# A change to a kernel

A Trainium2 kernel in raw Bass. Each change is traced through the code before it is run; then its result is given, and at the end why.

## The inputs

From the reference program:

~~~python
kernel_name = 'mk_vit_tower_cls_d1_tok_img512_r4_f68a9a'
~~~

The reference program's inputs, by name, type and shape:

~~~text
x: float32 [8, 32, 32, 29]
cls_tok: float32 [1, 1, 128]
L0_tok_W: float32 [29, 128]
L0_attn_qkv_w: float32 [384, 128]
L0_attn_qkv_b: float32 [384]
L0_attn_out_w: float32 [128, 128]
L0_attn_out_b: float32 [128]
L0_ffn_ln1_g: float32 [128]
L0_ffn_ln1_b: float32 [128]
L0_ffn_wq: float32 [128, 128]
L0_ffn_wk: float32 [128, 128]
L0_ffn_wv: float32 [128, 128]
L0_ffn_wo: float32 [128, 128]
L0_ffn_ln2_g: float32 [128]
L0_ffn_ln2_b: float32 [128]
L0_ffn_wr: float32 [128, 64]
L0_ffn_w1: float32 [64, 128, 512]
L0_ffn_b1: float32 [64, 512]
L0_ffn_w2: float32 [64, 512, 128]
L0_ffn_b2: float32 [64, 128]
~~~

## The kernel

This version passes the check below. Parts that the changes do not touch are left out, as marked.

~~~python
from contextlib import ExitStack
import numpy as np
import concourse.bass as bass
from concourse import mybir
ALU = mybir.AluOpType
ACT = mybir.ActivationFunctionType
AX_X = mybir.AxisListType.X
F32 = mybir.dt.float32
F32R = mybir.dt.float32r
BF16 = mybir.dt.bfloat16
I32 = mybir.dt.int32
U32 = mybir.dt.uint32
P = 128
D = 128
H = 8
C = D // H
B = 8
S = 1024
NC = S // P
NT = NC + 1
F_IN = 29
E = 64
F = 512
FC = F // P
TOPK = 2
CAP = 2 * (B * (S + 1) * TOPK // E)
SLOTS = E * CAP
SC = CAP // P
EPS = 1e-5
# ... lines 30 to 32 left out
OUT_OF_BOUNDS = float(1 << 20)
# ... lines 34 to 36 left out
ROW = D + 4
TOK = NT * P
TOT = B * TOK
# ... lines 40 to 56 left out
FINISH = ("tv7", "ct0", "ct1", "oc", "o0", "o1")
# ... lines 58 to 60 left out
ROUTE = ("xa", "xb", "xc", "lga", "lgb", "posa", "posb")
# ... lines 62 to 75 left out
CYCLE = [turns(k, True, True) for k in range(4)]
# ... lines 77 to 79 left out
    def __init__(self, pair, k, prev=True, nxt=True, done=False):
        self.start = False
        self.done = done
        self.pair, self.k, self.prev, self.nxt = pair, k, prev, nxt
        self.n = 4 * pair + k
        self.names = CYCLE[k] if prev and nxt else LAST if prev else FIRST
        before = sum(len(c) for c in CYCLE)
# ... lines 87 to 90 left out
    def turn(self, name):
        return self.base + self.names.index(name)
class Outside(Slot):
    def __init__(self, n):
        self.n, self.start = n, n < 0
        self.names = PROLOGUE if n < 0 else TAIL
        self.base = 0 if n < 0 else Slot(B // 2 - 1, 3).base + len(LAST)
        self.pair, self.k = (0, -1) if n < 0 else (B // 2, 0)
        self.prev, self.nxt = n >= 0, n < 0
def build(nc, x, cls_tok, pe, tokW, wq1, wk1, wv1, bq1, bk1, bv1, wo1, bo1,
          ln1g, ln1b, wq2, wk2, wv2, wo2, ln2g, ln2b, wr, w1, b1, w2, b2,
          ident_d, headmask_d, headmaskT_d, lower_d, iota_d, valid_d, token_d, out):
    ctx = ExitStack()
    with ctx:
        def sb(name, shape, dt=F32):
            return ctx.enter_context(nc.sbuf_tensor(name, shape, dt))
        def psum(name, shape):
            return ctx.enter_context(nc.psum_tensor(name, shape, F32))
        def sem(name):
            return ctx.enter_context(nc.semaphore(name))
# ... lines 111 to 113 left out
        ident = sb("ident", [P, P])
        headmask = sb("headmask", [P, H])
        headmaskT = sb("headmaskT", [P, P])
        lower = sb("lower", [P, P], BF16)
        ones_bf = sb("ones_bf", [P, P], BF16)
        ones_f = sb("ones_f", [P, 1])
        iota1 = sb("iota1", [P, E])
        valid = sb("valid", [P, NT])
# ... lines 122 to 126 left out
        wo = sb("wo", [P, 2, D])
# ... lines 128 to 133 left out
        g2 = sb("g2", [P, D])
        c2 = sb("c2", [P, D])
        wrt = sb("wrt", [P, E])
        b1t = sb("b1t", [P, FC, E])
        clst = sb("clst", [P, D])
        token = sb("token", [P, NT])
        zero = sb("zero", [P, SC * ROW])
        xT = sb("xT", [F_IN, S])
        hb = sb("hb", [P, 2, NT, D])
        G = sb("G", [P, 2, NT, D])
        N = sb("N", [P, NT, D])
        st = sb("st", [P, NT, 6])
        sm = sb("sm", [P, 8, NT])
# ... lines 147 to 164 left out
        avs = sb("avs", [P, 2, 256])
        U = sb("U", [P, 2, NC, H, C])
        Ux = sb("Ux", [P, NC, C + 1])
        rden = sb("rden", [P, NC])
        Ut = sb("Ut", [P, NC, H, C + 1])
        clc = sb("clc", [P, 2])
        ctxT = sb("ctxT", [P, NT, P])
        csc = sb("csc", [H, 10])
        pc = sb("pc", [H, S])
        pcs = sb("pcs", [P, P])
        pcT = sb("pcT", [P, NC, 32])
        cm = sb("cm", [P, D])
        cmv = sb("cmv", [H, D])
# ... lines 178 to 183 stand in the diff
        e1 = sb("e1", [P, TOPK, NT])
        oh = sb("oh", [P, TOPK, NT, E])
        ohs = sb("ohs", [P, NT, E], BF16)
        run = sb("run", [P, NT + 1, E], BF16)
        pos = sb("pos", [P, NT, E])
        pk = sb("pk", [P, TOPK, NT])
        keep = sb("keep", [P, TOPK, NT])
        rt = sb("rt", [P, 12, NT])
        sidx = sb("sidx", [P, NT, TOPK], U32)
        w1t = [nT[:, 0:4, :].rearrange("p c s -> p (c s)"), nT[:, 4:8, :].rearrange("p c s -> p (c s)")]
        w2t = [ctxT[:, 0:4, :], ctxT[:, 4:8, :]]
        wide = N[:, :, :].rearrange("p c d -> p (c d)")
        xflat = [wide[:, SC * ROW * i:SC * ROW * (i + 1)] for i in range(2)]
        xin = [t.rearrange("p (c r) -> p c r", r=ROW) for t in xflat]
# ... lines 198 to 216 left out
        vtick = sb("vtick", [P, 1])
        consts = sb("consts", [P, 5, NT])
        tick = sb("tick", [P, 1])
# ... lines 220 to 223 left out
        ps = psum("ps", [P, 6, 512])
        psV = psum("psV", [P, 512])
        psX = psum("psX", [P, 512])
        x4 = psX[:, :].rearrange("p (c d) -> p c d", d=D)
        xcol = psX[:, 0:1]
        xhc = psX[:, 0:NC * H]
        xrow = psX[0:1, 0:D]
        xm = psX[0:NC, 0:P]
        xav = psX[:, 0:2 * P]
        names = """const clear minus cls init zeroed attended x
# ... lines 234 to 249 stand in the diff
        def slots(eng, slot):
            slot(Slot(0, 0, prev=False))
            with eng.Fori(0, B // 2 - 1) as r:
                for k in (1, 2, 3):
                    slot(Slot(r, k))
                slot(Slot(r + 1, 0))
            for k in (1, 2, 3):
                slot(Slot(B // 2 - 1, k, nxt=k < 3, done=True))
        def chain(eng, name, links, count):
            seen = [0]
            def link(ins):
                seen[0] += 1
                assert seen[0] <= links
                ins.then_inc(s[name], 1)
                eng.wait_ge(s[name], links * count + seen[0])
            return link
        block = ctx.enter_context(nc.Block())
        @block.sync
        def _(sp):
# ... lines 269 to 305 left out
            def sp_slot(z):
# ... lines 307 to 313 left out
                if z.prev and z.k in (3, 0) and z.nxt:
                    b = 2 * z.pair if z.k == 3 else 2 * z.pair - 1
                    sp.wait_ge(s["res"], b + 1)
                    sp.dma_start(stream[bass.ds(b * NT * P, NT * P), :].rearrange("(c p) d -> p c d", p=P),
                                 G[:, (z.k + 1) % 2, :, :]).then_inc(s["resd%d" % ((z.k + 1) % 2)], 16)
                sp.wait_ge(s["xfree"], z.turn("tm5") + 1)
                maxima_rows(4)
                if z.nxt:
                    for p in range(2):
                        sp.wait_ge(s["p2"], UNITS * z.n + 4 * NC * (p + 1))
                        stack(p, z)
                sp.wait_ge(s["xfree"], z.turn("tm7") + 1)
                maxima_rows(6)
                if z.nxt:
                    sp.wait_ge(s["p2"], UNITS * z.n + 12 * NC)
                    stack(2)
                    spread_class(z.n + 1)
                    sp.wait_ge(s["xfree"], z.turn("tm9") + 1)
# ... lines 332 to 335 left out
            z = Outside(-1)
            sp.wait_ge(s["xfree"], z.turn("k1") + 1)
# ... lines 338 to 341 left out
            sp.wait_ge(s["xfree"], z.turn("tm1") + 1)
            maxima_rows(0)
            slots(sp, sp_slot)
            for i in range(2):
                sp.wait_ge(s["resd%d" % i], 16 * (B // 2 - 1))
            sp.wait_ge(s["p2"], UNITS * 2 * B)
            for b in range(B - 2):
# ... lines 349 to 365 stand in the diff
                    sp.wait_ge(s["yo"], e + 1)
# ... lines 367 to 372 stand in the diff
                for k in range(TOPK):
                    row = k * TOT + b * TOK
                    sp.dma_start(gain[b][k], shares[row:row + TOK, :].rearrange("(p c) d -> p (c d)", p=P)
                                 ).then_inc(s["yl%d" % b], 16)
            for b in range(B):
                sp.wait_ge(s["whole"], b + 1)
                rows = gain[b][0].rearrange("p (c d) -> p c d", d=D)
                sp.dma_start(out[b, 1:S + 1, :].rearrange("(c p) d -> p c d", p=P), rows[:, 1:NT, :]
                             ).then_inc(s["out"], 16)
                sp.dma_start(out[b, 0:1, :], rows[0:1, 0, :]).then_inc(s["out"], 16)
            sp.wait_ge(s["out"], 32 * B)
        @block.tensor
        def _(pe_):
            pe_.wait_ge(s["const"], 16 * CONSTS)
            pe_.wait_ge(s["init"], 3)
            def turn(z, name):
                v = z.turn(name)
                if later(v):
                    pe_.wait_ge(s["xfree"], v)
            def maxima(n, h, c, i):
# ... lines 393 to 395 left out
                if u >= 3 or later(n):
                    pe_.wait_ge(s["p1u"], UNITS * n + (TAKEN_0 + bank_free(u)))
# ... lines 398 to 400 left out
            def turn_maxima(z, n, h, name):
                turn(z, name)
                pe_.wait_ge(s["mr"], n * H + h + 1)
                pe_.transpose(xm, mr[:, h, :].bitcast(F32), ident[:, :]).then_inc(s["xfull"], 1)
# ... lines 405 to 414 left out
            def values(n, w, h, c):
# ... lines 416 to 419 left out
                for j in range(4):
                    mm = pe_.matmul(psV[32 * j:32 * j + 32, 0:256], vt[:, w, c, h, :],
                                    pr[:, t % 4, 256 * j:256 * j + 256], start=(c == 0), stop=(c == NC - 1))
                mm.then_inc(s["av"], 1)
            def turn_values(z, n, h, name):
                turn(z, name)
                pe_.wait_ge(s["avs"], n * H + h + 1)
                pe_.transpose(xav[:, 0:P], avs[:, h % 2, 0:P], ident[:, :])
                pe_.transpose(xav[:, P:2 * P], avs[:, h % 2, P:2 * P], ident[:, :]).then_inc(s["xfull"], 1)
            def prepare(z, name):
# ... lines 430 to 432 left out
                if name in ("e0", "e1"):
# ... lines 434 to 436 left out
                    for c in range(4):
                        mm = pe_.matmul(x4[:, c, :], xT[:, (4 * i + c) * P:(4 * i + c + 1) * P], tokw[:, :],
                                        start=True, stop=True)
                elif name in ("nt0", "nt1"):
                    i = int(name[2])
                    pe_.wait_ge(s["normn"], NT * j + 4 + 4 * i)
                    for c in range(4):
                        mm = pe_.transpose(x4[:, c, :], N[:, 1 + 4 * i + c, :], ident[:, :])
                elif name == "ntc":
                    pe_.wait_ge(s["normn"], NT * j + NT)
                    mm = pe_.transpose(psX[:, 0:P], N[:, 0, :], ident[:, :])
# ... lines 448 to 492 left out
            def finish(z, name):
                a, w = (z.k - 1) % 4 // 2, (z.k - 1) % 2
                turn(z, name)
                if name in ("ct0", "ct1"):
                    i = int(name[2])
                    pe_.wait_ge(s["ctx"], H * z.n)
                    for c in range(4):
                        mm = pe_.transpose(x4[:, c, :], U[:, w, 4 * i + c, :, :].rearrange("p h c -> p (h c)"),
                                           ident[:, :])
                elif name == "oc":
                    mm = pe_.matmul(xrow, clc[:, w:w + 1], wo[:, a, :], start=True, stop=True)
                elif name in ("o0", "o1"):
                    for c in range(4):
                        mm = pe_.matmul(x4[:, c, :], ctxT[:, 1 + 4 * int(name[1]) + c, :], wo[:, a, :],
                                        start=True, stop=True)
                mm.then_inc(s["xfull"], 1)
            def route(z, name):
                b = 2 * z.pair if z.k == 3 else 2 * z.pair - 1
                turn(z, name)
                if name in ("xa", "xb"):
                    if name == "xa":
                        pe_.wait_ge(s["x2"], b + 1)
                    for c in range(4):
                        mm = pe_.transpose(x4[:, c, :], x2[:, (1 if name == "xa" else 5) + c, :], ident[:, :])
                elif name == "xc":
                    mm = pe_.transpose(psX[:, 0:P], x2[:, 0, :], ident[:, :])
                elif name == "lga":
                    for c in range(NC):
                        mm = pe_.matmul(psX[:, c * E:(c + 1) * E], ctxT[:, 1 + c, :], wrt[:, :], start=True, stop=True)
                elif name == "lgb":
                    mm = pe_.matmul(psX[:, 0:E], ctxT[:, 0, :], wrt[:, :], start=True, stop=True)
                elif name in ("posa", "posb"):
                    if name == "posa":
                        pe_.wait_ge(s["oh"], b + 1)
                    for i, c in enumerate(range(1, NT) if name == "posa" else (0,)):
                        o = psX[:, i * E:(i + 1) * E]
                        pe_.matmul(o, lower[:, :], ohs[:, c, :], start=True, stop=False)
                        mm = pe_.matmul(o, ones_bf[:, :], run[:, c, :], start=False, stop=True)
                mm.then_inc(s["xfull"], 1)
            def pe_slot(z):
                n = z.n
                w = z.k % 2
                for h in range(H):
                    for c in range(NC):
# ... lines 537 to 563 left out
                        for name in ROUTE:
                            if name in z.names and t == step(name, z.k):
                                route(z, name)
            z = Outside(-1)
# ... lines 568 to 570 left out
            for h in range(3):
                for c in range(NC):
                    for i in range(2):
                        maxima(0, h, c, i)
                if h < 2:
                    turn_maxima(z, 0, h, "tm%d" % h)
            slots(pe_, pe_slot)
# ... lines 578 to 588 stand in the diff
            pe_.sem_inc(s["yp"], 2)
            def turn_slots(e, g, i):
                pe_.wait_ge(s["xi%d" % i], 16 * g + 16)
                pe_.wait_ge(s["xt"], e + 1)
                for c in range(SC):
                    mm = pe_.transpose(psX[:, c * P:(c + 1) * P], xin[i][:, c, 0:D], ident[:, :])
                mm.then_inc(s["tp"], 1)
            def up(e, g, i):
                pe_.wait_ge(s["xt"], e + 2)
                pe_.wait_ge(s["ws"], e + 3)
                for f in range(FC):
                    pe_.wait_ge(s["gl"], FC * e + f + 1)
                    pe_.matmul(ps[:, f, :], w1h[i][:, f:F:FC], xh[i], start=True, stop=False)
                    pe_.matmul(ps[:, f, :], w1l[i][:, f:F:FC], xh[i], start=False, stop=False)
                    pe_.matmul(ps[:, f, :], w1h[i][:, f:F:FC], xl[i], start=False, stop=True).then_inc(s["hp"], 1)
            def down(e, g, i):
# ... lines 605 to 607 left out
                for c in range(SC):
                    for f in range(FC):
                        mm = pe_.matmul(ps[:, 4 + i, c * P:(c + 1) * P], hid[i][:, f, c * P:(c + 1) * P],
                                        w2t[i][:, f, :], start=(f == 0), stop=(f == FC - 1))
                mm.then_inc(s["yp"], 1)
# ... lines 613 to 626 left out
        def _(act):
# ... lines 628 to 639 left out
            def prepare(z, name):
# ... lines 641 to 655 left out
                if name in ("nt0", "nt1", "ntc"):
# ... lines 657 to 661 left out
                    if a == 0:
                        ins = act.activation(dst, src, ACT.Copy)
# ... lines 664 to 686 left out
            def finish(z, name):
                i = int(name[2])
                act.wait_ge(s["xfull"], z.turn(name) + 1)
                act.activation(ctxT[:, 1 + 4 * i:5 + 4 * i, :].rearrange("p c s -> p (c s)"), psX[:, :], ACT.Identity,
                               bias=bv[:, 0:1] if (z.k - 1) % 4 // 2 == 0 else 0.0).then_inc(s["xfree"], 1)
            def route(z, name):
                b = 2 * z.pair if z.k == 3 else 2 * z.pair - 1
                if name == "rexp":
                    act.wait_ge(s["gd"], b + 1)
                    act.activation(rt[:, 1, :], rt[:, 0, :], ACT.Exp).then_inc(s["ge"], 1)
                    return
                dst, src = {"xa": (ctxT[:, 1:5, :], x4), "xb": (ctxT[:, 5:9, :], x4), "xc": (ctxT[:, 0, :], psX[:, 0:P]),
                            "lga": (lg[:, 1:NT, :], psX[:, :].rearrange("p (c e) -> p c e", e=E)),
                            "lgb": (lg[:, 0, :], psX[:, 0:E]),
                            "posa": (pos[:, 1:NT, :], psX[:, :].rearrange("p (c e) -> p c e", e=E)),
                            "posb": (pos[:, 0, :], psX[:, 0:E])}[name]
                act.wait_ge(s["xfull"], z.turn(name) + 1)
                act.activation(dst, src, ACT.Copy).then_inc(s["xfree"], 1)
            NORM = ("n1", "n2", "n3", "n4", "n5", "n6", "n7", "n8", "n0")
            ACT_PREPARE = NORM + ("nt0", "q0", "k0", "nt1", "q1", "k1", "ntc", "vc", "v0", "v1", "cq0", "cq1", "cexp", "cf")
            ACT_ROUTE = ("xa", "xb", "xc", "lga", "lgb", "rexp", "posa", "posb")
            def act_slot(z):
                n = z.n
                for h in range(H):
                    for c in range(NC):
                        t = NC * h + c
                        for i in range(2):
                            act.wait_ge(s["p2"], UNITS * n + 2 * t + i + 1)
# ... lines 715 to 730 left out
                        for name in ("ct0", "ct1"):
                            if z.prev and t == step(name, z.k):
                                finish(z, name)
                        for name in ACT_PREPARE:
                            if z.nxt and t == step(name, z.k):
                                prepare(z, name)
                        for name in ACT_ROUTE:
                            if z.prev and z.k in (3, 0) and t == step(name, z.k):
                                route(z, name)
            z = Outside(-1)
            for name in ACT_PREPARE:
                prepare(z, name)
            for h in range(2):
                turn_maxima(z, 0, h, "tm%d" % h)
                class_exp(0, h)
# ... lines 746 to 755 stand in the diff
                    e = 2 * g + i
                    act.wait_ge(s["yp"], e + 1)
                    for f in range(FC):
                        act.wait_ge(s["hp"], FC * (e + 2) + f + 1)
                        act.activation(hid[i][:, f, :], ps[:, f, :],
                                       ACT.Gelu_apprx_tanh, bias=b1t[:, f, bass.ds(e, 1)]).then_inc(s["gl"], 1)
        @block.vector
        def _(dve):
            dve.sem_inc(s["p1u"], TAKEN_0)
            dve.memset(zero[:, :], 0.0)
            dve.memset(clst[:, :], 0.0).then_inc(s["clear"], 1)
            dve.memset(ones_bf[:, :], 1.0)
            dve.memset(ones_f[:, :], 1.0)
            dve.memset(run[:, :, :], 0.0)
# ... lines 770 to 781 left out
            def maxima(n, w, h, c, i):
                u = U_HEAD * h + 2 * c + i
                dve.wait_ge(s["p1"], UNITS * n + u + 1)
                dve.tensor_reduce(mxu[:, w, h, c, i:i + 1], ps[:, 3 + u % 3, :], AX_X, ALU.max).then_inc(s["p1u"], 1)
            def row_maxima(n, w, h):
                dve.wait_ge(s["p1u"], UNITS * n + (TAKEN_0 + U_HEAD * (h + 1)))
                dve.tensor_reduce(mr[:, h, :], mxu[:, w, h, :, :], AX_X, ALU.max).then_inc(s["mr"], 1)
# ... lines 789 to 792 left out
            def split_values(z, n, w, h, name):
                dve.wait_ge(s["xfull"], z.turn(name) + 1)
                dve.wait_ge(s["ut"], n * H + h + 1)
                v4 = xav.rearrange("p (i j e) -> p j i e", i=2, j=4)
                dve.tensor_tensor(Ux[:, :, :].rearrange("p (j i) e -> p j i e", i=2), v4[:, :, :, 0:C + 1],
                                  Ut[:, :, h, :].rearrange("p (j i) e -> p j i e", i=2), ALU.add).then_inc(s["xfree"], 1)
            def weigh(z, name):
                dve.wait_ge(s["xfree"], z.turn(name) + 1)
                dve.reciprocal(rden[:, :], Ux[:, :, C]).then_inc(s["rden"], 1)
            def divide(n, w, h):
                dve.wait_ge(s["rden"], n * H + h + 1)
                dve.tensor_tensor(U[:, w, :, h, :], Ux[:, :, 0:C], rden[:, :].unsqueeze(2).broadcast_to([P, NC, C]),
                                  ALU.mult).then_inc(s["ctx"], 1)
            def statistics(src, count, part, both=False):
                if part == 0 and later(count):
                    dve.wait_ge(s["ln"], count)
                for c in range(3 * part, 3 * part + 3):
                    ins = dve.bn_stats(st[:, c, :], src[:, c, :])
# ... lines 811 to 862 left out
                    dve.tensor_copy(csc[:, 0:1], psX[0:H, 0:1]).then_inc(s["xfree"], 1)
                elif name == "pt":
                    dve.tensor_copy(pcT[:, :, 0:H], xhc.rearrange("p (h c) -> p c h", c=NC)).then_inc(s["xfree"], 1)
# ... lines 866 to 872 left out
                    dve.tensor_tensor(cm[:, :], psX[:, 0:D], headmaskT[:, :], ALU.mult).then_inc(s["xfree"], 1)
                    dve.sem_inc(s["cmk"], 1)
            def finish(z, name):
                a, w = (z.k - 1) % 4 // 2, (z.k - 1) % 2
                t = (hb if a == 0 else G)[:, w]
                if name.startswith("stat0"):
                    part = "abc".index(name[5])
                    dve.wait_ge(s["xfree"], z.turn("o1" if part else "o0") + 1)
                    statistics(t, 2 * z.n - (1 if isinstance(z, Outside) else 0), part, a == 0)
                    return
                dve.wait_ge(s["xfull"], z.turn(name) + 1)
                if name == "oc":
                    if a == 0:
                        dve.wait_ge(s["biased"], 2 * z.pair + w + 1)
                    else:
                        dve.wait_ge(s["normg"], 2 * z.pair + (1 if z.k == 3 else 0))
                    ins = dve.tensor_tensor(t[0:1, 0, :], xrow, t[0:1, 0, :], ALU.add)
                else:
                    cs = slice(1 + 4 * int(name[1]), 5 + 4 * int(name[1]))
                    ins = dve.tensor_tensor(t[:, cs, :], x4, t[:, cs, :], ALU.add)
                ins.then_inc(s["xfree"], 1)
            def route(z, name, link):
# ... lines 895 to 904 left out
                    dve.tensor_tensor(rt[:, 0, :], mv[:, :, 1], mv[:, :, 0], ALU.subtract).then_inc(s["gd"], 1)
# ... lines 906 to 935 left out
                elif name == "routb":
                    dve.wait_ge(s["x2f"], b + 1)
                    for k in range(TOPK):
                        ins = dve.tensor_tensor(sidx[:, :, k], rt[:, 4 + k, :], rt[:, 8 + k, :], ALU.add)
# ... lines 940 to 943 left out
                elif name == "routc":
# ... lines 945 to 949 left out
                    for k in range(TOPK):
                        ins = dve.tensor_tensor(x2w[:, :, D + 1 + k], rt[:, 3 + k, :], keep[:, k, :], ALU.mult)
                    ins.then_inc(s["gated"], 1)
                    dve.wait_ge(s["gated"], b + 1)
                    dve.tensor_scalar(token[:, :], token[:, :], float(TOK), None, ALU.add).then_inc(s["tok"], 1)
            STATISTICS = ("stat1a", "stat1b", "stat1c")
            DVE_PREPARE = ("q0", "k0", "q1", "k1", "qc", "ck", "cc", "cmaxa", "cmaxb", "pt", "co")
            DVE_ROUTE = ("rmaxa", "rmaxb", "ridxa", "ridxb", "roha", "rohb", "rred", "routa", "routb", "routc")
            def dve_slot(z):
# ... lines 959 to 961 left out
                rlink = chain(dve, "rlink", R_LINKS, 2 * z.pair if z.k == 3 else 2 * z.pair - 1)
                for h in range(H):
                    for c in range(NC):
# ... lines 965 to 1001 left out
                        elif z.nxt:
                            maxima(z.n + 1, 1 - w, h + 3 - H, c, 1)
            z = Outside(-1)
            qlink = chain(dve, "qclink", QC_LINKS, 0)
            for name in EMBED + STATISTICS + DVE_PREPARE:
                prepare(z, name, qlink)
            for h in range(3):
                for c in range(NC):
                    for i in range(2):
                        maxima(0, 0, h, c, i)
                if h < 2:
                    row_maxima(0, 0, h)
# ... lines 1014 to 1038 stand in the diff
            dve.sem_inc(s["xt"], 1)
            dve.sem_inc(s["ws"], 2)
            dve.sem_inc(s["mc"], 2)
            def take_slots(e, g, i):
                dve.wait_ge(s["tp"], e + 3)
                dve.tensor_copy(meta[:, i, :, :], xin[i][:, :, D:ROW]).then_inc(s["mc"], 1)
                dve.wait_ge(s["hp"], FC * (e + 1))
                dve.tensor_copy(xh[i], psX[:, :]).then_inc(s["xh"], 1)
                dve.wait_ge(s["xh"], e + 1)
                dve.tensor_tensor(xl[i], psX[:, :], xh[i].bitcast(F32), ALU.subtract).then_inc(s["xt"], 1)
                dve.wait_ge(s["wa%d" % i], 16 * g + 16)
                dve.tensor_copy(w1h[i], w1t[i]).then_inc(s["wh"], 1)
                dve.wait_ge(s["wh"], e + 1)
                dve.tensor_tensor(w1l[i], w1t[i], w1h[i].bitcast(F32), ALU.subtract).then_inc(s["ws"], 1)
            def take_down(e, g, i):
                dve.wait_ge(s["yp"], e + 3)
                dve.wait_ge(s["bb%d" % i], 16 * g + 16)
                dve.wait_ge(s["ysf"], e + 1)
                dve.wait_ge(s["mc"], e + 3)
                row, g0, g1, first = (meta[:, i, :, j] for j in range(4))
# ... lines 1059 to 1062 left out
                dve.tensor_tensor(yout[i], ps[:, 4 + i, :].rearrange("p (c d) -> p c d", d=D),
                                  b2t[i].unsqueeze(1).broadcast_to([P, SC, D]), ALU.add).then_inc(s["mk"], 1)
                dve.wait_ge(s["mk"], 2 * e + 1)
                dve.scalar_tensor_tensor(oidx[:, i, :], row, OUT_OF_BOUNDS, part[:, 0, :], ALU.add, ALU.add)
                dve.tensor_tensor(og[:, i, :], part[:, 1, :], part[:, 2, :], ALU.add).then_inc(s["mk"], 1)
                dve.wait_ge(s["mk"], 2 * e + 2)
                dve.tensor_tensor(yout[i], yout[i], og[:, i, :].unsqueeze(2).broadcast_to([P, SC, D]),
                                  ALU.mult).then_inc(s["yo"], 1)
# ... lines 1071 to 1083 left out
                dve.tensor_tensor(gain[b][0], gain[b][0], gain[b][1], ALU.add).then_inc(s["both"], 1)
                dve.wait_ge(s["both"], b + 1)
                dve.tensor_tensor(gain[b][0], gain[b][0], keepers[b], ALU.add).then_inc(s["whole"], 1)
        @block.gpsimd
        def _(pool):
# ... lines 1089 to 1092 left out
            pool.sem_inc(s["x2f"], 1)
            pool.sem_inc(s["ysf"], 2)
            last_slot = pool.to_reg(SLOTS - 1)
            last_share = pool.to_reg(TOPK * TOT - 1)
            pool.sem_inc(s["tok"], 1)
# ... lines 1098 to 1102 left out
            def norm(count, src=None, dst=None, add=None):
                link = chain(pool, "lnlink", LN_LINKS, count)
                pool.wait_ge(s["st"], count + 1)
                v = [sm[:, i, :] for i in range(8)]
                k = [consts[:, i, :] for i in range(5)]
                pool.tensor_tensor(v[0], st[:, :, 1], st[:, :, 4], ALU.add)
                pool.tensor_tensor(v[1], st[:, :, 1], st[:, :, 4], ALU.subtract)
                link(pool.tensor_tensor(v[2], st[:, :, 2], st[:, :, 5], ALU.add))
                pool.tensor_tensor(v[6], v[0], k[1], ALU.mult)
                pool.tensor_tensor(v[3], v[1], k[1], ALU.mult)
                link(pool.tensor_tensor(v[5], v[2], k[2], ALU.mult))
                if dst is not None:
                    link(pool.tensor_tensor(dst, src, v[6].unsqueeze(2).broadcast_to([P, NT, D]), ALU.subtract))
                    pool.tensor_tensor(src, src, add, ALU.add).then_inc(s["res"], 1)
                pool.tensor_tensor(v[7], v[3], v[3], ALU.mult)
                link(pool.tensor_tensor(v[0], v[5], k[3], ALU.add))
                link(pool.tensor_tensor(v[2], v[0], v[7], ALU.add))
                link(pool.tensor_tensor(v[4], v[2], k[0], ALU.pow))
                if dst is None:
                    link(pool.tensor_tensor(v[5], v[6], v[4], ALU.mult))
                    pool.tensor_tensor(v[3], v[5], k[4], ALU.mult).then_inc(s["ln"], 1)
                    return
                pool.tensor_tensor(dst, dst, v[4].unsqueeze(2).broadcast_to([P, NT, D]), ALU.mult
                                   ).then_inc(s["ln"], 1)
# ... lines 1127 to 1144 left out
                pool.tensor_tensor(v[3], v[7], k[4], ALU.mult).then_inc(s["ln"], 2)
# ... lines 1146 to 1150 left out
            def norm_next(z):
# ... lines 1152 to 1154 left out
                if a == 0:
                    pool.wait_ge(s["normn"], NT * (z.n + 1) + NT)
                    pool.tensor_tensor(hb[:, w], hb[:, w], bo[:, :].unsqueeze(1).broadcast_to([P, NT, D]),
                                       ALU.add).then_inc(s["biased"], 1)
# ... lines 1159 to 1161 left out
            def expert_input(z):
                b = 2 * z.pair if z.k == 3 else 2 * z.pair - 1
                pool.wait_ge(s["ln"], 2 * z.n + 1)
                pool.tensor_tensor(x2[:, :, :], x2[:, :, :], g2[:, :].unsqueeze(1).broadcast_to([P, NT, D]),
                                   ALU.mult).then_inc(s["x2g"], 1)
                pool.wait_ge(s["x2g"], b + 1)
                pool.tensor_tensor(x2[:, :, :], x2[:, :, :], c2[:, :].unsqueeze(1).broadcast_to([P, NT, D]),
                                   ALU.add).then_inc(s["x2"], 1)
            def class_share(n, w, h):
                pool.wait_ge(s["pe"], n * H + h + 1)
                pool.tensor_tensor(Ut[:, :, h, 0:C], vcb[:, w, C * h:C * h + C].unsqueeze(1).broadcast_to([P, NC, C]),
                                   Ut[:, :, h, C:C + 1].broadcast_to([P, NC, C]), ALU.mult).then_inc(s["ut"], 1)
            def running(b):
                link = chain(pool, "runlink", RUN_LINKS, b)
                pool.wait_ge(s["ohr"], b + 1)
                pool.tensor_tensor(ohs[:, :, :], oh[:, 0, :, :], oh[:, 1, :, :], ALU.add).then_inc(s["ohs"], 1)
                pool.wait_ge(s["ohs"], b + 1)
                link(pool.tensor_tensor(run[:, 0, :], run[:, NT, :], ones_bf[:, 0:E], ALU.mult))
                for c in range(NT):
                    link(pool.tensor_tensor(run[:, c + 1, :], run[:, c, :], ohs[:, c, :], ALU.add))
                pool.sem_inc(s["oh"], 1)
            def ranks(b, turn):
                pool.wait_ge(s["xfree"], turn + 1)
# ... lines 1185 to 1203 stand in the diff
                for h in range(H):
                    if h + 2 < H:
                        class_share(n, w, h + 2)
                    elif z.nxt:
                        class_share(z.n + 1, 1 - w, h + 2 - H)
                    if not z.prev:
                        for e in range(h * E // H, (h + 1) * E // H):
                            pool.dma_start(slots_in[e * CAP:(e + 1) * CAP, :].rearrange("(p c) d -> p (c d)", p=P),
                                           zero[:, :]).then_inc(s["zeroed"], 16)
                    if z.prev and z.nxt and 2 <= h < 2 + CLEAR and not z.done:
                        at = (CLEAR * (z.n - 1) + h - 2) * CAP
                        pool.dma_start(shares[bass.ds(at, CAP), :].rearrange("(p c) d -> p (c d)", p=P),
                                       zero[:, 0:SC * D]).then_inc(s["blank"], 16)
# ... lines 1217 to 1220 left out
                    if h == 0 and z.nxt and z.k in (3, 0):
                        norm_next(z)
                    if h == 0 and z.prev and z.k in (3, 0):
                        expert_input(z)
                    if h == 4 and z.prev and z.k in (3, 0):
                        running(2 * z.pair if z.k == 3 else 2 * z.pair - 1)
                        ranks(2 * z.pair if z.k == 3 else 2 * z.pair - 1, z.turn("posb"))
# ... lines 1228 to 1234 stand in the diff
            norm_next(Outside(-1))
# ... lines 1236 to 1247 stand in the diff
                pool.tensor_tensor(tick[:, :], tick[:, :], tick[:, :], ALU.mult).then_inc(s["tick"], 1)
                for c in range(SC):
                    pool.indirect_dma_start(
                        out=shares, out_offset=bass.IndirectOffsetOnAxis(ap=oidx[:, i, c:c + 1], axis=0),
                        in_=yout[i][:, c, :], in_offset=None, bounds_check=last_share,
                        oob_is_err=False).then_inc(s["yst%d" % i], 16)
            def sent(g, i):
                pool.wait_ge(s["yst%d" % i], 16 * SC * g + 16 * SC)
                pool.sem_inc(s["ysf"], 1)
            pool.wait_ge(s["blank"], 16 * TOPK * TOT // CAP)
            send(0, 0)
            with pool.Fori(0, E // 2 - 1) as g:
# ... lines 1260 to 1272 left out
def kernel(**inputs):
# ... lines 1274 to 1277 left out
    def row(a):
# ... lines 1279 to 1318 left out
~~~

## The check

Each version is built for the chip and then run in the instruction-level simulator with its race detector on. The run must end, and the outputs must be finite and agree with the reference within bounds. A version can fail by a data race, a semaphore race, a deadlock, NaN or inf, wrong values, a read of memory that it has not written, or a refusal by the build. The simulator fills memory that was never written with NaN and refuses most reads of bytes that still belong to an earlier tile.

## Change 1, to the kernel above

~~~diff
--- before.py
+++ after.py
@@ -178,6 +178,8 @@
         crd = sb("crd", [P, 1])
         x2w = sb("x2w", [P, NT, ROW])
         x2 = x2w[:, :, 0:D]
+        x2z = sb("x2z", [P, NT, ROW])
+        xz = x2z[:, :, 0:D]
         lg = sb("lg", [P, NT, E])
         mv = sb("mv", [P, NT, 8])
         mi = sb("mi", [P, NT, 8], U32)
@@ -234,16 +236,19 @@
             xfull xfree stk0 stk1 stk2 stk3 mrow0 mrow1 p1 p1u mr p2 exp av avs pd pe ut
             st ln lnlink bothlink biased hi qclink ohr ohp bd cm ce cmk ctx x2 gd ge tok rlink consts ohs runlink oh scat sidx gated rden x2g pcs normg normn x2f res resd0 resd1
             wa0 wa1 wb0 wb1 bb0 bb1 xi0 xi1 tp xt xh wh ws hp gl yp yo yst0 yst1 done
-            tick mc mk blank kept yl0 yl1 yl2 yl3 yl4 yl5 yl6 yl7 both whole out ysf""".split()
+            lp la lc lx lvar lpow lsm lohs lz lacc tick mc mk blank kept yl0 yl1 yl2 yl3 yl4 yl5 yl6 yl7 both whole out ysf""".split()
         s = {n: sem("s_" + n) for n in names}
         LN_LINKS, BOTH_LINKS, QC_LINKS, R_LINKS, RUN_LINKS = 6, 9, 7, 10, 10
         CONSTS = 27
+        Z_LINKS = 25
         STK = 16 * (12 + 2)
         U_HEAD = 2 * NC
         T_ATT = H * NC
         CLEAR = TOPK * TOT // CAP // (2 * B - 4)
         UNITS = 2 * T_ATT
         TAKEN_0 = 1024
+        LP = {n: i + 1 for i, n in enumerate(("tv", "oc", "ct0", "ct1", "o0", "o1", "xa", "xc", "lga", "lgc", "xb",
+                                              "lgb", "posa", "posb"))}
         def bank_free(u):
             before = u - 3 if u >= 3 else max(v for v in range(UNITS) if v % 3 == u) - UNITS
             return before + 1
@@ -349,17 +354,20 @@
                 sp.dma_start(keepers[b].rearrange("p (c d) -> p c d", d=D),
                              stream[b * TOK:(b + 1) * TOK, :].rearrange("(c p) d -> p c d", p=P)
                              ).then_inc(s["kept"], 16)
+            def load_up(e, i):
+                sp.wait_ge(s["ws"], e + 1)
+                sp.dma_start(w1t[i], w1[bass.ds(e * D, D), :]).then_inc(s["wa%d" % i], 16)
             sp.wait_ge(s["attended"], 1)
+            for i in range(2):
+                load_up(i, i)
             sp.wait_ge(s["scat"], 16 * B * NT * TOPK)
-            with sp.Fori(0, E // 2) as g:
+            def load_expert(g, more):
                 for i in range(2):
                     e = 2 * g + i
                     sp.wait_ge(s["tp"], e + 1)
                     sp.wait_ge(s["mc"], e + 1)
                     sp.dma_start(xflat[i], slots_in[bass.ds(e * CAP, CAP), :].rearrange("(p c) d -> p (c d)", p=P)
                                  ).then_inc(s["xi%d" % i], 16)
-                    sp.wait_ge(s["ws"], e + 1)
-                    sp.dma_start(w1t[i], w1[bass.ds(e * D, D), :]).then_inc(s["wa%d" % i], 16)
                 for i in range(2):
                     e = 2 * g + i
                     sp.wait_ge(s["yp"], e + 1)
@@ -367,6 +375,11 @@
                     sp.dma_start(w2t[i], w2[bass.ds(e * P, P), :].rearrange("p (f d) -> p f d", d=D)).then_inc(
                         s["wb%d" % i], 16)
                     sp.dma_start(b2t[i], b2[bass.ds(e, 1), :].broadcast_to([P, D])).then_inc(s["bb%d" % i], 16)
+                for i in range(2 if more else 0):
+                    load_up(2 * g + (2 + i), i)
+            with sp.Fori(0, E // 2 - 1) as g:
+                load_expert(g, True)
+            load_expert(E // 2 - 1, False)
             for i in range(2):
                 sp.wait_ge(s["yst%d" % i], 16 * SC * (E // 2))
             for b in range(B):
@@ -578,11 +591,58 @@
             z = Outside(2 * B)
             for c in range(NC - LAG, NC):
                 values(z.n - 1, 1, H - 1, c)
-            turn_values(z, z.n - 1, H - 1, "tv7")
-            for name in FINISH[1:]:
-                finish(z, name)
-            for name in ROUTE:
-                route(z, name)
+            last = 2 * B
+            pe_.wait_ge(s["xfree"], z.base)
+            pe_.wait_ge(s["p1u"], UNITS * last + TAKEN_0)
+            pe_.wait_ge(s["avs"], last * H)
+            for i in range(2):
+                mm = pe_.transpose(ps[:, 0, i * P:(i + 1) * P], avs[:, 1, i * P:(i + 1) * P], ident[:, :])
+            mm.then_inc(s["lp"], 1)
+            pe_.matmul(ps[0:1, 3, 0:D], clc[:, 1:2], wo[:, 1, :], start=True, stop=True).then_inc(s["lp"], 1)
+            pe_.wait_ge(s["ctx"], last * H)
+            for i in range(2):
+                for c in range(4):
+                    mm = pe_.transpose(ps[:, 1 + i, c * P:(c + 1) * P],
+                                       U[:, 1, 4 * i + c, :, :].rearrange("p h c -> p (h c)"), ident[:, :])
+                mm.then_inc(s["lp"], 1)
+            for i in range(2):
+                pe_.wait_ge(s["lc" if i else "la"], 1)
+                for c in range(4):
+                    mm = pe_.matmul(ps[:, 4 + i, c * P:(c + 1) * P], ctxT[:, 1 + 4 * i + c, :], wo[:, 1, :],
+                                    start=True, stop=True)
+                mm.then_inc(s["lp"], 1)
+            def tokens_to_columns(chunks, bank):
+                for i, c in enumerate(chunks):
+                    mm = pe_.transpose(ps[:, bank, i * P:(i + 1) * P], xz[:, c, :], ident[:, :])
+                mm.then_inc(s["lp"], 1)
+            def logits(chunks, bank):
+                for i, c in enumerate(chunks):
+                    mm = pe_.matmul(ps[:, bank, i * E:(i + 1) * E], ctxT[:, c, :], wrt[:, :], start=True, stop=True)
+                mm.then_inc(s["lp"], 1)
+            pe_.wait_ge(s["lx"], 1)
+            tokens_to_columns(range(1, 5), 0)
+            tokens_to_columns((0,), 3)
+            pe_.wait_ge(s["la"], 2)
+            logits(range(1, 5), 2)
+            pe_.wait_ge(s["la"], 3)
+            logits((0,), 4)
+            pe_.wait_ge(s["lx"], 2)
+            tokens_to_columns(range(5, NT), 1)
+            pe_.wait_ge(s["la"], 4)
+            logits(range(5, NT), 3)
+            pe_.wait_ge(s["oh"], B - 1)
+            pe_.wait_ge(s["lohs"], 1)
+            before = run[:, NT:NT + 1, :]
+            rest = ps[:, 5, :].rearrange("p (c e) -> p c e", e=E)
+            pe_.matmul(rest, ones_bf[:, :], before.broadcast_to([P, NC, E]), start=True, stop=False)
+            for c in range(NC):
+                pe_.matmul(rest[:, c:, :], ones_bf[:, :], ohs[:, c:c + 1, :].broadcast_to([P, NC - c, E]),
+                           start=False, stop=False)
+            for c in range(NC):
+                mm = pe_.matmul(rest[:, c, :], lower[:, :], ohs[:, c + 1, :], start=False, stop=(c == NC - 1))
+            mm.then_inc(s["lp"], 1)
+            pe_.matmul(ps[:, 1, 0:E], lower[:, :], ohs[:, 0, :], start=True, stop=False)
+            pe_.matmul(ps[:, 1, 0:E], ones_bf[:, :], run[:, NT, :], start=False, stop=True).then_inc(s["lp"], 1)
             pe_.wait_ge(s["attended"], 1)
             pe_.sem_inc(s["hp"], 2 * FC)
             pe_.sem_inc(s["tp"], 2)
@@ -746,10 +806,16 @@
             slots(act, act_slot)
             z = Outside(2 * B)
             take_values(z.n - 1, H - 1)
-            for name in ("ct0", "ct1"):
-                finish(z, name)
-            for name in ACT_ROUTE:
-                route(z, name)
+            act.wait_ge(s["lp"], LP["ct0"])
+            act.activation(ctxT[:, 1:5, :].rearrange("p c s -> p (c s)"), ps[:, 1, :], ACT.Copy).then_inc(s["la"], 1)
+            act.wait_ge(s["lp"], LP["xa"])
+            act.activation(ctxT[:, 1:5, :].rearrange("p c s -> p (c s)"), ps[:, 0, :], ACT.Copy).then_inc(s["la"], 1)
+            act.wait_ge(s["lp"], LP["xc"])
+            act.activation(ctxT[:, 0, :], ps[:, 3, 0:P], ACT.Copy).then_inc(s["la"], 1)
+            act.wait_ge(s["lp"], LP["xb"])
+            act.activation(ctxT[:, 5:9, :].rearrange("p c s -> p (c s)"), ps[:, 1, :], ACT.Copy).then_inc(s["la"], 1)
+            act.wait_ge(s["gd"], B)
+            act.activation(rt[:, 1, :], rt[:, 0, :], ACT.Exp).then_inc(s["ge"], 1)
             act.sem_inc(s["gl"], FC)
             with act.Fori(0, E // 2) as g:
                 for i in range(2):
@@ -1014,25 +1080,111 @@
                     class_key(0, 0, h)
             slots(dve, dve_slot)
             z = Outside(2 * B)
-            split_values(z, z.n - 1, 1, H - 1, "tv7")
-            weigh(z, "tv7")
-            divide(z.n - 1, 1, H - 1)
-            for name in ("oc", "o0", "o1", "stat0a", "stat0b", "stat0c"):
-                finish(z, name)
-            dve.wait_ge(s["ln"], 2 * z.n)
-            for c in range(NT):
-                ins = dve.tensor_scalar(x2[:, c, :], G[:, 1, c, :], sm[:, 4, c:c + 1], sm[:, 3, c:c + 1], ALU.mult,
-                                        ALU.add)
-            ins.then_inc(s["x2g"], 1)
-            dve.wait_ge(s["x2g"], B)
-            dve.tensor_tensor(x2[:, :, :], x2[:, :, :], g2[:, :].unsqueeze(1).broadcast_to([P, NT, D]),
-                              ALU.mult).then_inc(s["x2g"], 1)
-            dve.wait_ge(s["x2g"], B + 1)
-            dve.tensor_tensor(x2[:, :, :], x2[:, :, :], c2[:, :].unsqueeze(1).broadcast_to([P, NT, D]),
-                              ALU.add).then_inc(s["x2"], 1)
-            rlink = chain(dve, "rlink", R_LINKS, B - 1)
-            for name in DVE_ROUTE:
-                route(z, name, rlink)
+            link = chain(dve, "lz", Z_LINKS, 0)
+            n = z.n - 1
+            row, columns = G[:, 1], [ps[:, 4 + i, :].rearrange("p (c d) -> p c d", d=D) for i in range(2)]
+            dve.wait_ge(s["lp"], LP["tv"])
+            dve.wait_ge(s["ut"], n * H + H)
+            v4 = ps[:, 0, 0:2 * P].rearrange("p (i j e) -> p j i e", i=2, j=4)
+            link(dve.tensor_tensor(Ux[:, :, :].rearrange("p (j i) e -> p j i e", i=2), v4[:, :, :, 0:C + 1],
+                                   Ut[:, :, H - 1, :].rearrange("p (j i) e -> p j i e", i=2), ALU.add))
+            dve.reciprocal(rden[:, :], Ux[:, :, C]).then_inc(s["rden"], 1)
+            divide(n, 1, H - 1)
+            dve.wait_ge(s["lp"], LP["oc"])
+            dve.wait_ge(s["normg"], B)
+            dve.tensor_tensor(row[0:1, 0, :], ps[0:1, 3, 0:D], row[0:1, 0, :], ALU.add).then_inc(s["lacc"], 1)
+            dve.wait_ge(s["lp"], LP["ct1"])
+            dve.tensor_copy(ctxT[:, 5:9, :].rearrange("p c s -> p (c s)"), ps[:, 2, :]).then_inc(s["lc"], 1)
+            dve.wait_ge(s["ln"], 2 * z.n - 1)
+            dve.wait_ge(s["normn"], NT * z.n)
+            dve.wait_ge(s["lacc"], 1)
+            dve.bn_stats(st[:, 0, :], row[:, 0, :])
+            for i in range(2):
+                dve.wait_ge(s["lp"], LP["o%d" % i])
+                cs = slice(1 + 4 * i, 5 + 4 * i)
+                dve.tensor_tensor(row[:, cs, :], columns[i], row[:, cs, :], ALU.add).then_inc(s["lacc"], 1)
+                dve.wait_ge(s["lacc"], 2 + i)
+                for c in range(1 + 4 * i, 5 + 4 * i):
+                    ins = dve.bn_stats(st[:, c, :], row[:, c, :])
+            link(ins)
+            v = [sm[:, i, :] for i in range(8)]
+            dve.tensor_tensor(v[0], st[:, :, 1], st[:, :, 4], ALU.add)
+            dve.tensor_tensor(v[1], st[:, :, 1], st[:, :, 4], ALU.subtract)
+            link(dve.tensor_tensor(v[2], st[:, :, 2], st[:, :, 5], ALU.add))
+            dve.tensor_scalar(v[6], v[0], -0.5, None, ALU.mult)
+            dve.tensor_scalar(v[5], v[2], 1.0 / D, EPS, ALU.mult, ALU.add)
+            link(dve.scalar_tensor_tensor(v[7], v[1], 0.25, v[1], ALU.mult, ALU.mult))
+            dve.tensor_tensor(v[0], v[5], v[7], ALU.add).then_inc(s["lvar"], 1)
+            dve.wait_ge(s["lpow"], 1)
+            dve.tensor_tensor(v[3], v[6], v[4], ALU.mult).then_inc(s["lsm"], 1)
+            dve.wait_ge(s["lsm"], 1)
+            def scaled(lo, hi):
+                for c in range(lo, hi):
+                    ins = dve.tensor_scalar(xz[:, c, :], row[:, c, :], sm[:, 4, c:c + 1], sm[:, 3, c:c + 1], ALU.mult,
+                                            ALU.add)
+                link(ins)
+                wide = [P, hi - lo, D]
+                link(dve.tensor_tensor(xz[:, lo:hi, :], xz[:, lo:hi, :], g2[:, :].unsqueeze(1).broadcast_to(wide),
+                                       ALU.mult))
+                dve.tensor_tensor(xz[:, lo:hi, :], xz[:, lo:hi, :], c2[:, :].unsqueeze(1).broadcast_to(wide),
+                                  ALU.add).then_inc(s["lx"], 1)
+            scaled(0, 5)
+            scaled(5, NT)
+            dve.wait_ge(s["ohp"], B - 1)
+            lgs = [ps[:, 4, 0:E]] + [ps[:, 2, i * E:(i + 1) * E] for i in range(4)]
+            lgs += [ps[:, 3, i * E:(i + 1) * E] for i in range(4)]
+            dve.tensor_copy(vtick[:, :], ones_f[:, :])
+            for some, name in ((range(0, 5), "lgc"), (range(5, NT), "lgb")):
+                dve.wait_ge(s["lp"], LP[name])
+                for c in some:
+                    ins = dve.max(mv[:, c, :], lgs[c])
+                link(ins)
+                for c in some:
+                    ins = dve.max_index(mi[:, c, :], mv[:, c, :], lgs[c])
+            link(ins)
+            dve.tensor_tensor(rt[:, 0, :], mv[:, :, 1], mv[:, :, 0], ALU.subtract).then_inc(s["gd"], 1)
+            for k in range(TOPK):
+                ins = dve.scalar_tensor_tensor(e1[:, k, :], mi[:, :, k], 1.0, valid[:, :], ALU.add, ALU.mult)
+            link(ins)
+            for k in range(TOPK):
+                ins = dve.tensor_tensor(oh[:, k, :, :], iota1[:, :].unsqueeze(1).broadcast_to([P, NT, E]),
+                                        e1[:, k, :].unsqueeze(2).broadcast_to([P, NT, E]), ALU.is_equal)
+            link(ins)
+            dve.tensor_tensor(ohs[:, :, :], oh[:, 0, :, :], oh[:, 1, :, :], ALU.add).then_inc(s["lohs"], 1)
+            dve.wait_ge(s["tok"], B)
+            dve.tensor_copy(x2z[:, :, D], token[:, :])
+            dve.tensor_copy(x2z[:, :, D + 3], e1[:, 0, :])
+            dve.wait_ge(s["ge"], B)
+            link(dve.tensor_scalar(rt[:, 2, :], rt[:, 1, :], 1.0, None, ALU.add))
+            link(dve.reciprocal(rt[:, 3, :], rt[:, 2, :]))
+            link(dve.tensor_tensor(rt[:, 4, :], rt[:, 3, :], rt[:, 1, :], ALU.mult))
+            for k in range(TOPK):
+                ins = dve.scalar_tensor_tensor(rt[:, 6 + k, :], e1[:, k, :], float(CAP), valid[:, :], ALU.mult,
+                                               ALU.mult)
+            dve.wait_ge(s["lp"], LP["posb"])
+            for k in range(TOPK):
+                dve.tensor_tensor(oh[:, k, 1:, :], ps[:, 5, :].rearrange("p (c e) -> p c e", e=E), oh[:, k, 1:, :],
+                                  ALU.mult)
+                ins = dve.tensor_tensor(oh[:, k, 0, :], ps[:, 1, 0:E], oh[:, k, 0, :], ALU.mult)
+            link(ins)
+            link(dve.tensor_reduce(pk[:, :, :], oh[:, :, :, :], AX_X, ALU.add))
+            link(dve.tensor_scalar(keep[:, :, :], pk[:, :, :], float(CAP), None, ALU.is_lt))
+            for k in range(TOPK):
+                dve.tensor_tensor(rt[:, 8 + k, :], keep[:, k, :], valid[:, :], ALU.mult)
+                ins = dve.tensor_tensor(rt[:, 10 + k, :], rt[:, 6 + k, :], pk[:, k, :], ALU.add)
+            link(ins)
+            for k in range(TOPK):
+                ins = dve.tensor_scalar(rt[:, 6 + k, :], rt[:, 8 + k, :], -OUT_OF_BOUNDS, OUT_OF_BOUNDS - CAP,
+                                        ALU.mult, ALU.add)
+            link(ins)
+            dve.wait_ge(s["x2f"], B)
+            for k in range(TOPK):
+                dve.tensor_tensor(x2z[:, :, D + 1 + k], rt[:, 3 + k, :], keep[:, k, :], ALU.mult)
+                ins = dve.tensor_tensor(sidx[:, :, k], rt[:, 10 + k, :], rt[:, 6 + k, :], ALU.add)
+            ins.then_inc(s["sidx"], 1)
+            dve.wait_ge(s["sidx"], B)
+            dve.sem_inc(s["gated"], 1)
+            dve.wait_ge(s["res"], B)
             dve.wait_ge(s["gated"], B)
             dve.sem_inc(s["attended"], 1)
             dve.sem_inc(s["yo"], 2)
@@ -1185,19 +1337,21 @@
                 for k in range(TOPK):
                     ins = pool.tensor_tensor(oh[:, k, :, :], oh[:, k, :, :], pos[:, :, :], ALU.mult)
                 ins.then_inc(s["ohp"], 1)
-            def scatter(b):
-                pool.wait_ge(s["sidx"], b + 1)
-                pool.wait_ge(s["gated"], b + 1)
-                pool.wait_ge(s["tick"], b + 1)
-                pool.tensor_tensor(tick[:, :], tick[:, :], tick[:, :], ALU.mult).then_inc(s["tick"], 1)
-                for c in range(NT):
+            def scatter(b, rows=x2w, some=range(NT), first=True, last=True):
+                if first:
+                    pool.wait_ge(s["sidx"], b + 1)
+                    pool.wait_ge(s["gated"], b + 1)
+                    pool.wait_ge(s["tick"], b + 1)
+                    pool.tensor_tensor(tick[:, :], tick[:, :], tick[:, :], ALU.mult).then_inc(s["tick"], 1)
+                for c in some:
                     for k in range(TOPK):
                         pool.indirect_dma_start(
                             out=slots_in, out_offset=bass.IndirectOffsetOnAxis(ap=sidx[:, c, k:k + 1], axis=0),
-                            in_=x2w[:, c, :], in_offset=None, bounds_check=last_slot,
+                            in_=rows[:, c, :], in_offset=None, bounds_check=last_slot,
                             oob_is_err=False).then_inc(s["scat"], 16)
-                pool.wait_ge(s["scat"], 16 * NT * TOPK * b + 16 * NT * TOPK)
-                pool.sem_inc(s["x2f"], 1)
+                if last:
+                    pool.wait_ge(s["scat"], 16 * NT * TOPK * b + 16 * NT * TOPK)
+                    pool.sem_inc(s["x2f"], 1)
             def pool_slot(z):
                 n = z.n
                 w = z.k % 2
@@ -1228,7 +1382,10 @@
                 if not z.prev:
                     pool.wait_ge(s["zeroed"], 16 * E)
                 if z.prev and z.k in (3, 0):
-                    scatter(2 * z.pair if z.k == 3 else 2 * z.pair - 1)
+                    if z.nxt:
+                        scatter(2 * z.pair if z.k == 3 else 2 * z.pair - 1)
+                    else:
+                        scatter(B - 2, some=range(5), last=False)
                     if z.k == 0:
                         for i in range(2):
                             pool.wait_ge(s["resd%d" % i], 16 * z.pair)
@@ -1236,12 +1393,12 @@
             for h in range(2):
                 class_share(0, 0, h)
             slots(pool, pool_slot)
-            norm(4 * B - 1)
-            pool.wait_ge(s["x2"], B)
+            pool.wait_ge(s["lvar"], 1)
+            pool.tensor_tensor(sm[:, 4, :], sm[:, 0, :], consts[:, 0, :], ALU.pow).then_inc(s["lpow"], 1)
+            scatter(B - 2, some=range(5, NT), first=False)
+            pool.wait_ge(s["lx"], 2)
             pool.tensor_tensor(G[:, 1], G[:, 1], hb[:, 1], ALU.add).then_inc(s["res"], 1)
-            running(B - 1)
-            ranks(B - 1, Outside(2 * B).turn("posb"))
-            scatter(B - 1)
+            scatter(B - 1, x2z)
             def send(e, i):
                 pool.wait_ge(s["yo"], e + 3)
                 pool.wait_ge(s["tick"], e + (B + 1))
~~~

### Trace

1. The hunks in order.
 - Buffers: `x2z`, view `xz`.
 - Names: ten semaphores, `Z_LINKS = 25`, table `LP`.
 - SP: `load_up` moves ahead of the `scat` wait; the expert loop is peeled into 31 trips plus one.
 - PE tail: new work in `ps` banks 0 to 5, counted on `lp`.
 - ACT tail: four copies (`la`) and the Exp (`ge`).
 - DVE tail: division, residual, statistics, normalisation, routing, `x2z`, `sidx`.
 - Pool: `scatter` is split for b=6; pow, the second half of scatter(6), the residual add and scatter(7) remain in the tail.

2. `LP` against PE. Increments run tv 1, oc 2, ct0 3, ct1 4, o0 5, o1 6, chunks 1-4 (xa) 7, chunk 0 (xc) 8, logits 1-4 (lga) 9, logits 0 (lgc) 10, chunks 5-8 (xb) 11, logits 5-8 (lgb) 12, rest 13, bank 1 ranks 14. The table gives the same numbers. ACT raises `la` after ct0, xa, xc, xb to 1, 2, 3, 4; PE asks for 1, 2, 3, 4 at the matching places.

3. Can the first tail writes hit live banks? PE waits `xfree >= z.base`, `p1u >= 256*16+1024` and `avs >= 128`. The second is all 4096 maxima plus `TAKEN_0`, freeing 3 to 5. The third follows the last values, which need the last exponentials, freeing 0 to 2. `avs[:, 1]` is h=7, and `clc[:, 1:2]` and `U[:, 1]` match w=(0-1)%4%2=1.

4. Reuse per bank.
 - Bank 0: DVE reads tv, then PE writes xa after `lx >= 1`, later on DVE's queue.
 - Bank 1: ACT's ct0 copy (`la` 1) precedes xb; the xb copy (`la` 4) precedes the last ranks.
 - Bank 2: DVE's copy gives `lc` before the logits.
 - Bank 3: oc is read by DVE before `lx`; xc by ACT as `la` 3; logits follow `la` 4.
 - Banks 4 and 5: both adds precede `lx` 1.
 
 DVE reads 4 and 2 for lgc while PE may write 1 and 3, and reads 3 only after lp 12, when PE goes to 5 and 1. The Trainium skill makes same-bank, same-quadrant overlap of engines a collision; no such pair appears.

5. `ctxT`: ACT overwrites chunks 1-4 at lp 7, after o0 (5) read them. Chunks 5-8 change at lp 11, after o1 (6). The dropped bias is right, as a=3//2=1 selected 0.0.

6. DVE links. Ux, statistics, v2, v7 make 4; two `scaled` calls give 8; two max links 10; index 11, e1 12, one-hot 13, the three gates 16, product 17, pk 18, keep 19, pair 20, offset 21. Is 21 against 25 a fault? The assertion asks at most 25, and count 0 makes each wait `seen[0]`, so spare links do no harm. Same-engine reads after writes have a link or a named wait (`rden`, `lacc`, `lsm`). The skill warns that such reads are stale without one.

7. Statistics and `sm`. `ln >= 31` follows the Pool norm of slot 15, ending Pool's use of `st` and `sm`. `normn >= 144`: prologue 9 plus 15 slots of 9 gives 144, so ACT's readers are done. The normalisation is v6=-0.5*v0, v7=0.25*v1*v1, v5=v2/D+EPS, then pow on Pool between `lvar` and `lpow`; v3=v6*v4 is minus mean over deviation. That agrees with `norm`.

8. Counts at the b=7 step. Slots cover b=0..6. `ohp` 7 follows ranks(6), which waited for posb, so PE and Pool have left the old `ohs`. `tok` is 1+7=8, `x2f` is 1+7=8 after both halves of scatter(6), `gd` and `ge` reach 8, and `normg` 8 equals the old oc wait. PE's `oh >= 7` gives `run[:, NT]` with image 6 included.

9. Ranks by matmul. `rest[j]` is chunk j+1. The first matmul starts all 512 columns of bank 5 from the running total. Trip c=0 adds chunk 0 to all eight, c=4 adds chunk 4 to j=4..7, c=7 adds chunk 7 to j=7. Then `lower` adds chunk j+1. Thus j receives chunks 0..j in full, as `running` gave. Only the first has start, so later ones accumulate by the skill's bit rule. Bank 1 holds chunk 0's ranks alone. Per-lane totals stay at most 72, exact in bf16.

10. Indices. For a kept row rt6=(e+1)*512, rt10 adds pk, and rt6 becomes -512; the sum is e*512+pk. A rejected row gets OUT_OF_BOUNDS-512, past the bound. All stay below 2^24. The rewrite of rt6 follows a link after rt10 read it.

11. Who writes `x2z` before scatter(7)? `scaled(0,5)` and `scaled(5,9)` fill columns 0..127 of nine chunks; D, D+3, D+1, D+2 come later. `sidx` increments on the last DVE instruction, and `gated` follows a wait on it. `sidx` is overwritten only after `x2f` 8.

12. Could Pool and DVE block each other? Slot 15 sends 10 DMAs; Pool waits `lvar`, which needs nothing later from Pool. It sends the other 8, waits scat 2016, raises `x2f`, waits `lx` 2, adds and scatters. DVE asks for `x2f` after `lvar` and `lx`. `tick` rises once for b=6, ending at 9 as `send` expects. The G add follows both `scaled` reads; `res >= 8` holds `attended` until the `hb` read is over.

13. SP. `load_up(0)` and `load_up(1)` wait `ws` 1 and 2, met by DVE's initial 2. In trip g=0 experts 2 and 3 wait `ws` 3 and 4, the splits of 0 and 1; g=15 loads 32 and 33; g=30 loads 62 and 63, and the last call loads none. `wa` thus gets 32 increments of 16 per side. Loading into `nT` before `scat` comes after `attended`, and the scatters read other buffers. No cycle: the wait for `ws` needs only already issued x and w1 loads and prior expert work.

14. Operands. `max` and `max_index` now read PSUM, which VectorE may do; each tensor op has at most one PSUM input. Pool touches none. `x2z` adds 4752 bytes per partition; the total cannot be formed with allocations left out. Aliases of `keepers` are left out too; the tail's old buffers were already live there.

15. The riskiest new access is the reuse of `ps` banks 3 and 1 across PE, ACT and DVE; `pe_.wait_ge(s["la"], 4)` closes both. Space, the hidden aliases and the builder's view of the overlapping rank group remain as residual doubt. The forecast is a pass.

Verdict before the run: it passes the check (chance of passing: 80 in 100).

### Result

The version passed the check. It also gave the right result on a Trainium2 chip.

## Why change 1 passed

A near version failed with a data race:

~~~text
RaceCondition: Single-core race (core 0)
WRITE(hb) without proper synchronization with prior op READ(hb) which is Pool instruction #807, but this WRITE is only synchronized with Pool instructions through #798.
Prior Instruction I-24268 :  PL TensorTensor wait:S[s_lx]>=2 out=[dt.float32@G_set+1152:[[2304, 128], [1, 1152]]] in=[dt.float32@G_set+1152:[[2304, 128], [1, 1152]], dt.float32@hb_set+1152:[[2304, 128], [1, 1152]]] op=AluOpType.add  update:S[s_res]++1
[cut]
~~~

From that version to this one:

~~~diff
--- before.py
+++ after.py
@@ -1185,4 +1185,5 @@
             dve.wait_ge(s["sidx"], B)
             dve.sem_inc(s["gated"], 1)
+            dve.wait_ge(s["res"], B)
             dve.wait_ge(s["gated"], B)
             dve.sem_inc(s["attended"], 1)
~~~

The weak place is the hand-over of `hb`. After both `scaled` calls, Pool runs `pool.tensor_tensor(G[:, 1], G[:, 1], hb[:, 1], ALU.add).then_inc(s["res"], 1)`. DVE's last Pool wait before that is `dve.wait_ge(s["x2f"], B)`. Pool raises that count before the add, so it proves nothing about the add. `gated` and `sidx` are DVE's own increments here.

`dve.wait_ge(s["res"], B)` ties `attended`, and so the expert phase behind it, to the add's completion. The near version lacks only this line. Its message names the Pool add waiting on `s_lx` with `hb_set+1152` as input, and a later `hb` write synchronized with Pool only through #798, while the add is #807. The message does not name the writer, and the lines that place expert buffers on `hb` are left out; it is likely an expert-phase write released by `attended`.

Before the change, the add stood ahead of `running(B - 1)` and `ranks`, whose later `ohp` increment DVE's routing likely awaited. Moving that work to PE and DVE removed the protection.

The rule comes from the message: an overwrite must be synchronized past the earlier reader.

The trace in hindsight. The forecast was right. Step 12 decided it: "`res >= 8` holds `attended` until the `hb` read is over".

Step 3 is false in "256*16+1024" and "all 4096 maxima". `T_ATT` is 8*8 = 64 and `UNITS` is 128, so the wait is 128*16+1024 = 3072 and the maxima number 2048. The bank conclusion survives.

Step 14 rested on left-out aliases and named those of `keepers` rather than `hb`, then ranked bank reuse as riskiest in step 15. The pass settles the doubts on space and on the builder's view of the overlapping rank group; the chip run gave right values too. The near version was not run on a chip.

To carry over. When work moves off an engine's queue, list the later waits that also proved an earlier read on that queue complete, and check that a buffer's release still waits on the reader's own semaphore or on another that proves that read complete.
